# A change to a kernel

A Trainium2 kernel in Tile for eight cores. Each change is traced through the code before it is run; then its result is given, and at the end why.

## The inputs

From the reference program:

~~~python
kernel_name = 'mk_prb_d1_jaxref_r4_628b53'
~~~

The reference program's inputs, by name, type and shape, before any split over the cores:

~~~text
L0_attn_x: bfloat16 [4, 1024, 512]
L0_attn_Wq: bfloat16 [512, 512]
L0_attn_bq: bfloat16 [512]
L0_attn_Wk: bfloat16 [512, 512]
L0_attn_bk: bfloat16 [512]
L0_attn_Wv: bfloat16 [512, 512]
L0_attn_bv: bfloat16 [512]
L0_attn_Wo: bfloat16 [512, 512]
L0_attn_bo: bfloat16 [512]
L0_ffn_gate_w: bfloat16 [8, 512]
L0_ffn_w1: bfloat16 [8, 704, 512]
L0_ffn_w2: bfloat16 [8, 512, 352]
~~~

## The kernel

This version passes the check below.

~~~python
import contextlib
import numpy as np
import ml_dtypes
import concourse.bass as bass
from concourse import mybir
from concourse.libnrt import PhysicalAddress
from concourse.masks import make_identity
from concourse.replica_groups import get_dma_mask_from_physical, logical_to_physical_core_id
BF = mybir.dt.bfloat16
F32 = mybir.dt.float32
I32 = mybir.dt.int32
U32 = mybir.dt.uint32
I16 = mybir.dt.int16
AF = mybir.ActivationFunctionType
ALU = mybir.AluOpType
AX = mybir.AxisListType
CAP = 176
NS = 8 * CAP
SCALE = 1.0 / np.sqrt(32.0)
def input_shard_spec():
    return {
        "L0_attn_x": (("core_a", "core_b"), None, None),
        "L0_attn_Wq": ("hbm", None),
        "L0_attn_Wk": ("hbm", None),
        "L0_attn_Wv": ("hbm", None),
        "L0_attn_bq": ("hbm",),
        "L0_attn_bk": ("hbm",),
        "L0_attn_bv": ("hbm",),
    }
def _tables():
    bf = ml_dtypes.bfloat16
    pos = np.arange(1024)
    cq = np.zeros((128, 1024), np.float32)
    ck = np.zeros((128, 1024), np.float32)
    sel = np.zeros((2, 128, 9, 32), np.float32)
    cq[24] = 1.0
    ck[0] = (pos // 128) * 128
    ck[1] = pos % 128
    ck[2] = 1.0
    for j, src in enumerate([0, 1, 0, 1, 2, 2, 2, 2, 2, 2]):
        sel[:, src, 8, j] = 1.0
    for r in range(16):
        cq[25 + r] = np.where(r > pos // 64, -128.0, 0.0)
        ck[3 + r] = (pos // 64 == r) * 1.0
        sel[:, 25 + r, 0:8, 10 + r] = 1.0
        sel[:, 3 + r, 8, 10 + r] = 1.0
    for h in range(8):
        s = 2.0 ** (-0.5 * (h + 1))
        rem = -(s * pos.astype(np.float64))
        for j in range(3):
            piece = rem.astype(np.float32).astype(bf)
            cq[3 * h + j] = piece.astype(np.float32)
            rem = rem - piece.astype(np.float64)
        sh = np.float32(s).astype(bf).astype(np.float64)
        sl = np.float32(s - sh).astype(bf).astype(np.float64)
        for hf in range(2):
            f = 2.0 ** (-4 * hf)
            sel[hf, 24, h, 0:2] = sh * f
            sel[hf, 24, h, 2:4] = sl * f
            for j in range(3):
                sel[hf, 3 * h + j, h, 4 + j] = f
    return cq.astype(bf), ck.astype(bf), sel.reshape(2, 128, 288).astype(bf)
def _target(arm, r):
    rank = arm.logical % 8
    phys = logical_to_physical_core_id(arm.logical - rank + r)
    pa = PhysicalAddress.from_phys(phys)
    mask = get_dma_mask_from_physical(arm.pa.phys, phys)
    return dict(pid=pa.pnc, routing_id=pa.rid, dma_engine_mask=mask), bin(mask).count("1")
def kernel(tc, ins, outs):
    nc = tc.nc
    out = outs[0]
    x = ins["L0_attn_x"][0]
    w1 = ins["L0_ffn_w1"]
    w2 = ins["L0_ffn_w2"]
    cq_np, ck_np, sel_np = _tables()
    cq_d = nc.inline_tensor(cq_np, name="tab_cq")
    ck_d = nc.inline_tensor(ck_np, name="tab_ck")
    sel_d = nc.inline_tensor(sel_np, name="tab_sel")
    par_np = np.zeros((128, 4), np.float32)
    odd = (np.arange(128) // 32) % 2
    for ab in range(2):
        par_np[:, ab] = odd == ab
        par_np[:, 2 + ab] = np.where(odd == ab, SCALE, 1.0)
    par_d = nc.inline_tensor(par_np, name="tab_par")
    pid = nc.partition_id()
    hf = pid % 2
    fh = (pid + 1) % 2
    ET = mybir.EngineType
    with (
        tc.sbuf_pool(name="cst", bufs=1) as cst,
        tc.sbuf_pool(name="wk2", bufs=2) as wk2,
        tc.sbuf_pool(name="wk4", bufs=4) as wk4,
        tc.psum_pool(name="psS", bufs=2) as psS,
        tc.psum_pool(name="psO", bufs=1) as psO,
        tc.psum_pool(name="psM", bufs=3) as psM,
        tc.tile_pool(name="dr", bufs=1, space=bass.MemoryType.DRAM) as dr,
        contextlib.ExitStack() as ctx,
    ):
        ctx.enter_context(tc.manual_schedule())
        elym = tc.sbuf_pool(name="ely", bufs=1)
        ely = elym.__enter__()
        wsrc = cst.tile([128, 512], BF, name="wsrc")
        nc.vector.memset(wsrc[:], 0.0)
        gw = ely.tile([8, 512], BF, name="gw")
        nc.gpsimd.dma_start(out=gw[:], in_=ins["L0_ffn_gate_w"][:, :])
        xa = ely.tile([128, 8, 512], BF, name="xa")
        xv = x.rearrange("(i h p) e -> p h i e", h=2, p=128)
        nc.sync.dma_start(out=xa[:, 0:2].unsqueeze(1), in_=xv[:, bass.ds(hf, 1), 0:2])
        nc.scalar.dma_start(out=xa[:, 2:4].unsqueeze(1), in_=xv[:, bass.ds(hf, 1), 2:4])
        nc.sync.dma_start(out=xa[:, 4:6].unsqueeze(1), in_=xv[:, bass.ds(fh, 1), 0:2])
        nc.scalar.dma_start(out=xa[:, 6:8].unsqueeze(1), in_=xv[:, bass.ds(fh, 1), 2:4])
        wT = {}
        for nm in ("Wk", "Wq", "Wv"):
            wT[nm] = ely.tile([128, 4, 256], BF, name=f"{nm}T")
            nc.sync.dma_start_transpose(out=wT[nm][:], in_=ins[f"L0_attn_{nm}"][:, :])
        xe_d = dr.tile([3 * NS, 512], BF, name="xe_d")
        y_d = dr.tile([3 * NS, 512], BF, name="y_d")
        epst = cst.tile([128, 1], F32, name="epst")
        nc.vector.memset(epst[:], 1e-5)
        dmy = cst.tile([128, 1], F32, name="dmy")
        nc.scalar.activation(dmy[:], epst[:], AF.Sqrt)
        onesb = ely.tile([128, 128], BF, name="onesb")
        nc.vector.memset(onesb[:], 1.0)
        idt = cst.tile([128, 128], BF, name="idt")
        make_identity(nc, idt[:])
        bqk = ely.tile([128, 2, 2], BF, name="bqk")
        for w, nm in enumerate(("bq", "bk")):
            nc.gpsimd.dma_start(out=bqk[:, w, :], in_=ins[f"L0_attn_{nm}"].rearrange("(g p) -> p g", p=128))
        bvb = ely.tile([128, 256], BF, name="bvb")
        nc.gpsimd.dma_start(out=bvb[:], in_=ins["L0_attn_bv"].rearrange("(o d) -> o d", o=1).broadcast_to([128, 256]))
        bob = ely.tile([128, 512], BF, name="bob")
        nc.gpsimd.dma_start(out=bob[:], in_=ins["L0_attn_bo"].rearrange("(o d) -> o d", o=1).broadcast_to([128, 512]))
        ltri = ely.tile([128, 128], BF, name="ltri")
        cmask = cst.tile([128, 128], BF, name="cmask")
        nc.gpsimd.affine_select(out=ltri[:], in_=onesb[:], pattern=[[1, 128]], compare_op=ALU.is_gt, fill=0.0, base=0, channel_multiplier=-1)
        nc.gpsimd.affine_select(out=cmask[:], in_=onesb[:], pattern=[[1, 128]], compare_op=ALU.is_ge, fill=0.0, base=0, channel_multiplier=-1)
        iota8 = cst.tile([128, 8], F32, name="iota8")
        nc.gpsimd.iota(iota8[:], pattern=[[1, 8]], base=0, channel_multiplier=0, allow_small_or_imprecise_dtypes=True)
        V = cst.tile([128, 8, 8, 64], BF, name="V")
        nc.gpsimd.memset(V[:, :, :, 32:64], 0.0)
        nc.gpsimd.memset(V[:, :, :, 32:33], 1.0)
        ck = ely.tile([128, 1024], BF, name="ck")
        cq = ely.tile([128, 1024], BF, name="cq")
        nc.vector.memset(ck[:], 0.0)
        nc.vector.memset(cq[:], 0.0)
        par = cst.tile([128, 4], F32, name="par")
        nc.scalar.dma_start(out=par[:], in_=par_d[:, :])
        sel = ely.tile([128, 288], BF, name="sel")
        nc.scalar.dma_start(out=sel[:].unsqueeze(1), in_=sel_d.rearrange("h p c -> p h c")[:, bass.ds(hf, 1)])
        nc.scalar.dma_start(out=ck[0:32, :], in_=ck_d[0:32, :])
        nc.scalar.dma_start(out=cq[0:48, :], in_=cq_d[0:48, :])
        nc.sync.dma_start(out=xe_d[0:NS, :].rearrange("(p r) e -> p r e", p=128), in_=wsrc[:].unsqueeze(1).to_broadcast([128, 11, 512]))
        def warm(n):
            wp = psS.tile([128, 2, 512], F32, name="wm", tag="S")
            for _ in range(n):
                nc.tensor.matmul(wp[:, 0, :], lhsT=wsrc[:, 0:128], rhs=wsrc[:], start=True, stop=True)
        w1T = [None] * 8
        w2T = [None] * 8
        xeT = [None] * 8
        def load_expert(e):
            a = cst.tile([128, 4, 704], BF, name=f"w1T{e}")
            nc.sync.dma_start_transpose(out=a[:], in_=w1[e])
            b = cst.tile([128, 3, 512], BF, name=f"w2T{e}")
            if e < 7:
                v = w2.rearrange("e h i -> (e h i)")
                v = bass.AP(v.tensor, e * 512 * 352, [[352, 512], [1, 384]])
                nc.sync.dma_start_transpose(out=b[:], in_=v)
            else:
                nc.sync.dma_start_transpose(out=b[:, 0:2, :], in_=w2[e][:, 0:256])
                nc.sync.dma_start_transpose(out=b[:, 2:3, :], in_=w2[e][:, 224:352])
                nc.gpsimd.memset(b[0:32, 2, :], 0.0)
            w1T[e], w2T[e] = a, b
        def load_xe(e):
            a = cst.tile([128, 4, CAP], BF, name=f"xeT{e}")
            nc.sync.dma_start_transpose(out=a[:], in_=xe_d[CAP * e : CAP * e + CAP, :])
            xeT[e] = a
        for e in range(3):
            load_expert(e)
        warm(7)
        gps = psM.tile([128, 4, 8], BF, name="gps", tag="M")
        for k in range(4):
            nc.tensor.transpose(gps[:, k, :], gw[:, 128 * k : 128 * k + 128], idt[0:8, 0:8])
        st = ely.tile([128, 8, 6], F32, name="st")
        mv = ely.tile([128, 8, 2], F32, name="mv")
        rstd = cst.tile([128, 8], F32, name="rstd")
        xn = cst.tile([128, 8, 512], BF, name="xn")
        xoT = ely.tile([128, 4, 512], BF, name="xoT")
        def stats(*ts):
            for t in ts:
                nc.vector.bn_stats(st[:, t, :], xa[:, t, :])
            for t in ts:
                nc.vector.bn_aggr(mv[:, t, :], st[:, t, :])
        def norm_dve(*ts):
            for t in ts:
                nc.vector.tensor_scalar(out=xn[:, t, :], in0=xa[:, t, :], scalar1=mv[:, t, 0:1], scalar2=rstd[:, t : t + 1], op0=ALU.subtract, op1=ALU.mult)
        xnT = [cst.tile([128, 4, 2, 2, 128], BF, name=f"xnT{c}") for c in range(2)]
        def xn_transpose(t, copy):
            i = t % 4
            tp = psM.tile([128, 4, 128], BF, name="tp", tag="M")
            for k in range(4):
                nc.tensor.transpose(tp[:, k, :], xn[:, t, 128 * k : 128 * k + 128], idt[:])
            copy(xnT[i // 2][:, :, i % 2, bass.ds(hf if t < 4 else fh, 1), :], tp[:].unsqueeze(2))
        def xo_transpose(t):
            tp = psM.tile([128, 4, 128], BF, name="tp", tag="M")
            for k in range(4):
                nc.tensor.transpose(tp[:, k, :], xa[:, t, 128 * k : 128 * k + 128], idt[:])
            nc.scalar.copy(xoT[:, :, 128 * t : 128 * t + 128], tp[:])
        xo_transpose(0)
        xo_transpose(1)
        stats(0, 1)
        g0 = ely.tile([128, 4, 8], BF, name="g0")
        nc.vector.tensor_copy(g0[:], gps[:])
        gsp = psM.tile([128, 8], F32, name="gsp", tag="M")
        for k in range(4):
            nc.tensor.matmul(gsp[:], lhsT=onesb[:], rhs=g0[:, k, :], start=k == 0, stop=k == 3)
        gmean = ely.tile([128, 8], F32, name="gmean")
        nc.vector.tensor_scalar(out=gmean[:], in0=gsp[:], scalar1=1.0 / 512, scalar2=None, op0=ALU.mult)
        gcf = ely.tile([128, 4, 8], F32, name="gcf")
        nc.vector.tensor_tensor(gcf[:], g0[:], gmean[:].unsqueeze(1).to_broadcast([128, 4, 8]), op=ALU.subtract)
        gT = ely.tile([128, 4, 16], BF, name="gT")
        nc.vector.tensor_copy(gT[:, :, 0:8], gcf[:])
        nc.vector.tensor_tensor(gT[:, :, 8:16], gcf[:], gT[:, :, 0:8], op=ALU.subtract)
        xo_transpose(2)
        xo_transpose(3)
        stats(2, 3)
        nc.scalar.activation(rstd[:, 0:4], mv[:, 0:4, 1], AF.Sqrt, bias=epst[:], scale=1.0)
        lps = psM.tile([128, 4, 16], F32, name="lps", tag="M")
        for t in range(4):
            for k in range(4):
                nc.tensor.matmul(lps[:, t, :], lhsT=xoT[:, k, 128 * t : 128 * t + 128], rhs=gT[:, k, :], start=k == 0, stop=k == 3)
        warm(4)
        stats(4)
        nc.vector.reciprocal(rstd[:, 0:4], rstd[:, 0:4])
        norm_dve(0, 1, 2, 3)
        for t in range(4):
            xn_transpose(t, nc.scalar.copy)
        warm(6)
        stats(5, 6, 7)
        nc.scalar.activation(rstd[:, 4:8], mv[:, 4:8, 1], AF.Sqrt, bias=epst[:], scale=1.0)
        nc.scalar.activation(dmy[:], dmy[:], AF.Exp)
        nc.vector.reciprocal(rstd[:, 4:8], rstd[:, 4:8])
        norm_dve(4, 5, 6, 7)
        xn_transpose(4, nc.vector.tensor_copy)
        xn_transpose(5, nc.vector.tensor_copy)
        xn_transpose(6, nc.scalar.copy)
        xn_transpose(7, nc.scalar.copy)
        lg2 = ely.tile([128, 4, 16], F32, name="lg2")
        nc.vector.tensor_copy(lg2[:], lps[:])
        lg = ely.tile([128, 4, 8], F32, name="lg")
        nc.vector.tensor_tensor(lg[:], lg2[:, :, 0:8], lg2[:, :, 8:16], op=ALU.add)
        mx = cst.tile([128, 4, 8], F32, name="mx")
        mi = ely.tile([128, 4, 8], U32, name="mi")
        for t in range(4):
            nc.vector.max(mx[:, t, :], lg[:, t, :])
        for t in range(4):
            nc.vector.max_index(mi[:, t, :], mx[:, t, :], lg[:, t, :])
        ef = ely.tile([128, 4, 2], F32, name="ef")
        nc.vector.tensor_copy(ef[:], mi[:, :, 0:2])
        msk = ely.tile([128, 2, 4, 8], F32, name="msk")
        for j in range(2):
            nc.vector.tensor_tensor(msk[:, j], iota8[:].unsqueeze(1).to_broadcast([128, 4, 8]), ef[:, :, j : j + 1].to_broadcast([128, 4, 8]), op=ALU.is_equal)
        mb = ely.tile([128, 4, 8], BF, name="mb")
        nc.vector.tensor_tensor(mb[:], msk[:, 0], msk[:, 1], op=ALU.add)
        bqkf = ely.tile([128, 2, 2, 2], F32, name="bqkf")
        for w in range(2):
            for ab in range(2):
                pc = 2 + ab if w == 0 else ab
                nc.gpsimd.tensor_scalar(out=bqkf[:, w, ab, :], in0=bqk[:, w, :], scalar1=par[:, pc : pc + 1], scalar2=par[:, ab : ab + 1], op0=ALU.mult, op1=ALU.mult)
        QT = [cst.tile([128, 2, 1024], BF, name=f"QT{g}") for g in range(2)]
        KT = [cst.tile([128, 2, 1024], BF, name=f"KT{g}") for g in range(2)]
        def proj_mm(nm, g, half, wide=False):
            ctab = ck if nm == "Wk" else cq
            cs = slice(512 * half, 512 * half + 512)
            xh = xnT[half][:].rearrange("p k i h c -> p k (i h c)")
            if wide:
                pw = psS.tile([128, 2, 512], F32, name="pqw", tag="S")
                ps = [pw[:, 0, :], pw[:, 1, :]]
            else:
                ps = [psM.tile([128, 512], F32, name="pqk", tag="M")[:] for _ in range(2)]
            for k in range(4):
                for j in range(4):
                    nc.tensor.matmul(ps[j % 2][32 * j : 32 * j + 32, :], lhsT=wT[nm][:, k, 128 * g + 32 * j : 128 * g + 32 * j + 32], rhs=xh[:, k, :], start=k == 0, stop=k == 3, tile_position=(0, 32 * j))
            for j in range(4):
                ar = 32 * (j ^ 1)
                hsel = 4 * g + j if nm == "Wq" else 8
                nc.tensor.matmul(ps[j % 2][ar : ar + 32, :], lhsT=sel[:, 32 * hsel : 32 * hsel + 32], rhs=ctab[:, cs], start=True, stop=True, tile_position=(0, ar))
            return ps
        def proj_evict(ps, nm, g, half):
            cs = slice(512 * half, 512 * half + 512)
            for ab in range(2):
                if nm == "Wq":
                    nc.scalar.activation(QT[g][:, ab, cs], ps[ab], AF.Identity, bias=bqkf[:, 0, ab, g : g + 1], scale=par[:, 2 + ab : 3 + ab])
                else:
                    nc.vector.tensor_scalar(out=KT[g][:, ab, cs], in0=ps[ab], scalar1=bqkf[:, 1, ab, g : g + 1], scalar2=None, op0=ALU.add)
        def proj_chunk(nm, g, half):
            proj_evict(proj_mm(nm, g, half), nm, g, half)
        def v_chunk(t):
            ps = psM.tile([128, 256], F32, name="pv", tag="M")
            xh = xnT[t // 4][:].rearrange("p k i h c -> p k (i h c)")
            for k in range(4):
                nc.tensor.matmul(ps[:], lhsT=xh[:, k, 128 * (t % 4) : 128 * (t % 4) + 128], rhs=wT["Wv"][:, k, :], start=k == 0, stop=k == 3)
            nc.vector.tensor_tensor(V[:, t, :, 0:32], ps[:].rearrange("p (h d) -> p h d", h=8), bvb[:].rearrange("p (h d) -> p h d", h=8), op=ALU.add)
        pk = proj_mm("Wk", 0, 0, wide=True)
        pps = psM.tile([128, 4, 8], F32, name="pps", tag="M")
        for t in range(4):
            for s in range(t):
                nc.tensor.matmul(pps[:, t, :], lhsT=onesb[:], rhs=mb[:, s, :], start=s == 0, stop=False)
            nc.tensor.matmul(pps[:, t, :], lhsT=ltri[:], rhs=mb[:, t, :], start=t == 0, stop=True)
        pq = proj_mm("Wq", 0, 1, wide=True)
        pos = ely.tile([128, 2, 4, 8], F32, name="pos")
        for j in range(2):
            nc.vector.tensor_tensor(pos[:, j], msk[:, j], pps[:], op=ALU.mult)
        pj = ely.tile([128, 2, 4], F32, name="pj")
        nc.vector.reduce_sum(pj[:], pos[:], axis=AX.X)
        ov = ely.tile([128, 2, 4], F32, name="ov")
        row = ely.tile([128, 2, 4], F32, name="row")
        rowi = cst.tile([128, 2, 4], I32, name="rowi")
        nc.vector.scalar_tensor_tensor(out=row[:], in0=ef[:].rearrange("p t j -> p j t"), scalar=float(CAP), in1=pj[:], op0=ALU.mult, op1=ALU.add)
        for c in (CAP, 2 * CAP):
            nc.vector.tensor_scalar(out=ov[:], in0=pj[:], scalar1=float(c), scalar2=float(NS - CAP), op0=ALU.is_ge, op1=ALU.mult)
            nc.vector.tensor_tensor(row[:], row[:], ov[:], op=ALU.add)
        nc.vector.tensor_copy(rowi[:], row[:])
        proj_evict(pk, "Wk", 0, 0)
        scat = []
        for t in range(4):
            for j in range(2):
                si = nc.gpsimd.indirect_dma_start(out=xe_d[:], out_offset=bass.IndirectOffsetOnAxis(ap=rowi[:, j, t : t + 1], axis=0), in_=xn[:, t, :], in_offset=None)
                for p_ in scat:
                    tc.declare_no_dep(si.ins, p_.ins, reason="slot rows are distinct")
                scat.append(si)
        wts = cst.tile([128, 2, 4], F32, name="wts")
        ee = cst.tile([128, 4], F32, name="ee")
        nc.vector.tensor_tensor(ee[:], mx[:, :, 1], mx[:, :, 0], op=ALU.subtract)
        nc.vector.tensor_tensor(ee[:], ee[:], rstd[:, 0:4], op=ALU.mult)
        nc.scalar.activation(ee[:], ee[:], AF.Exp)
        proj_evict(pq, "Wq", 0, 1)
        xb = cst.tile([128, 4, 512], F32, name="xb")
        nc.gpsimd.tensor_tensor(xb[:], xa[:, 0:4], bob[:].unsqueeze(1).to_broadcast([128, 4, 512]), op=ALU.add)
        O2 = cst.tile([128, 8, 256], BF, name="O2")
        WoT = cst.tile([128, 4, 512], BF, name="WoT")
        hbuf = {}
        def expert_chunk(e, c):
            if c == 0:
                hbuf[e] = wk2.tile([128, 3, CAP], BF, name="h")
            h = hbuf[e]
            w3 = 96 if e < 7 else 128
            if c < 3:
                c0 = (0, 128, 352 - w3)[c]
                n = (128, 128, w3)[c]
                gu = psM.tile([128, 2, CAP], F32, name="gu", tag="M")
                for v in range(2):
                    for k in range(4):
                        nc.tensor.matmul(gu[0:n, v, :], lhsT=w1T[e][:, k, 352 * v + c0 : 352 * v + c0 + n], rhs=xeT[e][:, k, :], start=k == 0, stop=k == 3)
                th = wk4.tile([128, CAP], BF, name="th")
                nc.scalar.activation(th[0:n], gu[0:n, 0, :], AF.Tanh, scale=0.5)
                def rest():
                    ga = wk4.tile([128, CAP], BF, name="ga")
                    nc.vector.scalar_tensor_tensor(out=ga[0:n], in0=th[0:n], scalar=1.0, in1=gu[0:n, 0, :], op0=ALU.add, op1=ALU.mult)
                    nc.vector.tensor_tensor(h[0:n, c, :], ga[0:n], gu[0:n, 1, :], op=ALU.mult)
                rest()
                return
            for q in range(2):
                yp = psM.tile([88, 512], F32, name="yp", tag="M")
                for m in range(3):
                    n = 128 if m < 2 else w3
                    nc.tensor.matmul(yp[:], lhsT=h[0:n, m, 88 * q : 88 * q + 88], rhs=w2T[e][0:n, m, :], start=m == 0, stop=m == 2)
                ys = wk4.tile([88, 512], BF, name="ys", tag="row")
                if q == 0:
                    nc.vector.tensor_copy(ys[:], yp[:])
                else:
                    nc.scalar.copy(ys[:], yp[:])
                nc.sync.dma_start(out=y_d[CAP * e + 88 * q : CAP * e + 88 * q + 88, :], in_=ys[:])
        BLK = [(512, 512), (256, 256), (0, 256)]
        units = []
        for qb, (b0, bn) in enumerate(BLK):
            for hp in range(4):
                if qb == 0:
                    us = [[(kt, 0, 0)] for kt in range(5)] + [[(5, 128, 0), (7, 384, 384)], [(6, 256, 0)]]
                elif qb == 1:
                    us = [[(0, 0, 0), (1, 0, 256)], [(2, 0, 0), (3, 128, 256)]]
                else:
                    us = [[(0, 0, 0), (1, 128, 256)]]
                for n, u in enumerate(us):
                    units.append((qb, hp, n == 0, n == len(us) - 1, u))
        pts, ops_, obs = {}, {}, {}
        def emit_s(un):
            qb, hp, first, last, pieces = units[un]
            g, ab = hp // 2, hp % 2
            sp = psS.tile([128, 2, 512], F32, name="sp", tag="S")
            w = 0
            b0, bn = BLK[qb]
            for kt, q0, col in pieces:
                nq = bn - q0
                w = col + nq
                for j in range(2):
                    rows = slice(64 * j, 64 * j + 64)
                    nc.tensor.matmul(sp[:, j, col : col + nq], lhsT=KT[g][rows, ab, 128 * kt : 128 * kt + 128], rhs=QT[g][rows, ab, b0 + q0 : b0 + bn], start=True, stop=True)
            pt = wk4.tile([128, 2, 512], BF, name="pt")
            nc.scalar.activation(pt[:, :, 0:w], sp[:, :, 0:w], AF.Exp)
            pts[un] = pt
        def emit_mask(un):
            qb, hp, first, last, pieces = units[un]
            pt = pts[un]
            for kt, q0, col in pieces:
                if 128 * kt >= BLK[qb][0]:
                    nc.vector.tensor_tensor(pt[:, :, col : col + 128], pt[:, :, col : col + 128], cmask[:].unsqueeze(1).to_broadcast([128, 2, 128]), op=ALU.mult)
        def emit_pv(un):
            qb, hp, first, last, pieces = units[un]
            g, ab = hp // 2, hp % 2
            pt = pts.pop(un)
            if first:
                ops_[qb, hp] = psO.tile([128, 512], F32, name="op", tag="O")
            op = ops_[qb, hp]
            bn = BLK[qb][1]
            for pn, (kt, q0, col) in enumerate(pieces):
                for j in range(2):
                    hl = 4 * g + 2 * j + ab
                    nc.tensor.matmul(op[64 * j : 64 * j + 64, q0:bn], lhsT=V[:, kt, hl, :], rhs=pt[:, j, col : col + bn - q0], start=first and pn == 0, stop=last, tile_position=(0, 64 * j), skip_group_check=True)
            if last:
                ob = wk4.tile([128, 512], BF, name="ob")
                nc.vector.tensor_copy(ob[:, 0:bn], op[:, 0:bn])
                obs[qb, hp] = ob
        def finish(qb, hp):
            g, ab = hp // 2, hp % 2
            ob = obs.pop((qb, hp))
            nt = BLK[qb][1] // 128
            tp = psM.tile([128, 4, 2, 64], BF, name="tpo", tag="M")
            for n in range(nt):
                o = 128 * (2 * (n % 2) + n // 2 if nt == 4 else n)
                nc.tensor.transpose(tp[:, n].rearrange("p j d -> p (j d)"), ob[:, o : o + 128], idt[:])
            rc = wk4.tile([128, 4, 2, 1], F32, name="rc")
            nc.vector.reciprocal(rc[:, 0:nt], tp[:, 0:nt, :, 32:33])
            t0 = BLK[qb][0] // 128
            ov_ = O2[:, t0 : t0 + nt].rearrange("p q (g j a d) -> p q g j a d", g=2, j=2, a=2)[:, :, g, :, ab, :]
            nc.vector.tensor_tensor(ov_, tp[:, 0:nt, :, 0:32], rc[:, 0:nt].to_broadcast([128, nt, 2, 32]), op=ALU.mult)
        def gather_y(t):
            for j in range(2):
                nc.gpsimd.indirect_dma_start(out=xn[:, 2 * t + j, :], out_offset=None, in_=y_d[:], in_offset=bass.IndirectOffsetOnAxis(ap=rowi[:, j, t : t + 1], axis=0))
        def exchange(qb):
            n = BLK[qb][1] // 256
            t0 = BLK[qb][0] // 128
            for arm in tc.SwitchCoreId([ET.Pool], n=128):
                rank = arm.logical % 8
                h = rank % 2
                for dst, par_ in ((rank ^ 1, 1 - h), (rank, h)):
                    kw, _ = _target(arm, dst)
                    dst_ap = Ox[qb][:, h].rearrange("p i d -> p (i d)")
                    cc.remote_dma(dst_ap, O2[:, t0 + n * par_ : t0 + n * par_ + n].rearrange("p i d -> p (i d)"), remote_sem=cc.sems[4 + qb], **kw)
            cc.wait_inc(cc.sems[4 + qb], 32, acquire=[Ox[qb][:]])
        def project(i):
            tp = psM.tile([128, 4, 128], BF, name="tp", tag="M")
            for k in range(4):
                nc.tensor.transpose(tp[:, k, :], Ox[max(0, 2 - i)][:, k // 2, max(0, i - 2), 128 * (k % 2) : 128 * (k % 2) + 128], idt[:])
            oT = wk2.tile([128, 4, 128], BF, name="oT")
            nc.scalar.copy(oT[:], tp[:])
            wp = psM.tile([128, 512], F32, name="wp", tag="M")
            for j in range(2):
                nc.tensor.matmul(wp[:], lhsT=dg[:, j, i, :], rhs=xn[:, 2 * i + j, :], start=j == 0, stop=False)
            for k in range(4):
                nc.tensor.matmul(wp[:], lhsT=oT[:, k, :], rhs=WoT[:, k, :], start=False, stop=k == 3)
            nc.vector.tensor_tensor(res[:, i, :], wp[:], xb[:, i, :], op=ALU.add)
        def send(i):
            for arm in tc.SwitchCoreId([ET.Pool], n=128):
                rank = arm.logical % 8
                kw, n = _target(arm, 0)
                cc.remote_dma(fin[:, i, rank, :], res[:, i, :], remote_sem=cc.sems[i], **kw)
        def store(i):
            for arm in tc.SwitchCoreId([ET.Pool, ET.SP], n=128):
                rank = arm.logical % 8
                if rank == 0:
                    tot = sum(bin(get_dma_mask_from_physical(logical_to_physical_core_id(arm.logical + r), arm.pa.phys)).count("1") for r in range(8))
                    cc.wait_inc(cc.sems[i], tot, acquire=[fin[:, i]])
                    for h in range(2):
                        ov_ = out.rearrange("b (i h p) e -> p i h b e", i=4, h=2)[:, i, h]
                        nc.sync.dma_start(out=ov_, in_=fin[:, i].rearrange("p (b h) e -> p h b e", h=2)[:, h])
        NP = len(units) // 2
        order = [(e, c) for e in range(8) for c in range(3)]
        chunks = []
        for n, ec in enumerate(order):
            chunks.append(("e",) + ec)
            if n >= 4 and (n - 4) % 3 == 0:
                chunks.append(("e", (n - 4) // 3, 3))
        chunks.append(("e", 7, 3))
        assert len(chunks) == 32
        plan = {n: [] for n in range(NP)}
        plan[0] = [("p", "Wk", 0, 1), ("v", 4), ("v", 5)]
        plan[1] = [("v", 6), ("v", 7), ("p", "Wk", 1, 0)]
        plan[2] = [("p", "Wq", 1, 1), ("p", "Wk", 1, 1)]
        plan[3] = [("p", "Wq", 0, 0)]
        plan[4] = [("p", "Wq", 1, 0)]
        for n, k in zip(range(3, 14), (2, 2, 3, 3, 3, 3, 3, 3, 3, 3, 4)):
            for _ in range(k):
                plan[n].append(chunks.pop(0))
        def run(c):
            {"p": proj_chunk, "e": expert_chunk, "v": v_chunk}[c[0]](*c[1:])
        def attn_pair(n, pend):
            ch = plan[n]
            a, b = 2 * n, 2 * n + 1
            if n + 1 < NP:
                emit_s(a + 2)
                emit_s(b + 2)
            emit_pv(a)
            if units[b][2]:
                for c in ch[:1]:
                    run(c)
                ch = ch[1:]
            emit_pv(b)
            for c in ch[:1]:
                run(c)
            for qb, hp in pend:
                finish(qb, hp)
                if hp == 3:
                    exchange(qb)
            for c in ch[1:]:
                run(c)
            if n + 1 < NP:
                emit_mask(a + 2)
                emit_mask(b + 2)
            return [units[un][0:2] for un in (a, b) if units[un][3]]
        emit_s(0)
        emit_s(1)
        nc.vector.tensor_scalar(out=wts[:, 0], in0=ee[:], scalar1=1.0, scalar2=2.0, op0=ALU.add, op1=ALU.mult)
        nc.vector.reciprocal(wts[:, 0], wts[:, 0])
        nc.vector.tensor_tensor(wts[:, 1], wts[:, 0], ee[:], op=ALU.mult)
        dg = cst.tile([128, 2, 4, 128], BF, name="dg")
        for t in range(4):
            v_chunk(t)
        emit_mask(0)
        emit_mask(1)
        pend = []
        for n in range(NP):
            if n == 0:
                load_xe(0)
                load_xe(1)
                load_xe(2)
                load_expert(3)
                load_xe(3)
            if 1 <= n < 5:
                load_expert(n + 3)
                load_xe(n + 3)
            if n == 5:
                nc.sync.dma_start_transpose(out=WoT[:], in_=ins["L0_attn_Wo"][:, :])
                elym.__exit__(None, None, None)
                late = ctx.enter_context(tc.sbuf_pool(name="late", bufs=1))
                Ox = [late.tile([128, 2, bn // 256, 256], BF, name=f"Ox{n_}") for n_, (_, bn) in enumerate(BLK)]
                res = late.tile([128, 4, 512], BF, name="res")
                fin = late.tile([128, 4, 8, 512], BF, name="fin")
                cc = ctx.enter_context(tc.collective(replica_groups=[list(range(8))], shared_outs=[o[:] for o in Ox] + [fin[:]], sems=7))
            pend = attn_pair(n, pend)
            if n == 14:
                for t in (3, 2, 1, 0):
                    gather_y(t)
            if n in (16, 17):
                project(19 - n)
                send(19 - n)
            if n == 18:
                store(3)
                store(2)
                project(1)
                send(1)
            if 5 <= n < 9:
                for j in range(2):
                    nc.vector.tensor_scalar(out=dg[:, j, n - 5, :], in0=idt[:], scalar1=wts[:, j, n - 5 : n - 4], scalar2=None, op0=ALU.mult)
        for qb, hp in pend:
            finish(qb, hp)
            if hp == 3:
                exchange(qb)
        store(1)
        warm(8)
        project(0)
        send(0)
        store(0)
~~~

## The check

Each version is built for the chip and then run in the instruction-level simulator with its race detector on. The run must end, and the outputs must be finite and agree with the reference within bounds. A version can fail by a data race, a semaphore race, a deadlock, NaN or inf, wrong values, a read of memory that it has not written, or a refusal by the build. The simulator fills memory that was never written with NaN and refuses most reads of bytes that still belong to an earlier tile. Tile gives a tile its slot at its first write; tiles of one tag take their slots in the order in which the code first writes them, while other ready work may be reordered; a deadlock over slots is found when the kernel is built.

## Change 1, to the kernel above

~~~diff
--- before.py
+++ after.py
@@ -91,7 +91,7 @@
         tc.sbuf_pool(name="wk2", bufs=2) as wk2,
         tc.sbuf_pool(name="wk4", bufs=4) as wk4,
         tc.psum_pool(name="psS", bufs=2) as psS,
-        tc.psum_pool(name="psO", bufs=1) as psO,
+        tc.psum_pool(name="psO", bufs=2) as psO,
         tc.psum_pool(name="psM", bufs=3) as psM,
         tc.tile_pool(name="dr", bufs=1, space=bass.MemoryType.DRAM) as dr,
         contextlib.ExitStack() as ctx,
@@ -106,8 +106,8 @@
         xa = ely.tile([128, 8, 512], BF, name="xa")
         xv = x.rearrange("(i h p) e -> p h i e", h=2, p=128)
         nc.sync.dma_start(out=xa[:, 0:2].unsqueeze(1), in_=xv[:, bass.ds(hf, 1), 0:2])
-        nc.scalar.dma_start(out=xa[:, 2:4].unsqueeze(1), in_=xv[:, bass.ds(hf, 1), 2:4])
-        nc.sync.dma_start(out=xa[:, 4:6].unsqueeze(1), in_=xv[:, bass.ds(fh, 1), 0:2])
+        nc.scalar.dma_start(out=xa[:, 4:6].unsqueeze(1), in_=xv[:, bass.ds(fh, 1), 0:2])
+        nc.sync.dma_start(out=xa[:, 2:4].unsqueeze(1), in_=xv[:, bass.ds(hf, 1), 2:4])
         nc.scalar.dma_start(out=xa[:, 6:8].unsqueeze(1), in_=xv[:, bass.ds(fh, 1), 2:4])
         wT = {}
         for nm in ("Wk", "Wq", "Wv"):
@@ -205,62 +205,43 @@
             for k in range(4):
                 nc.tensor.transpose(tp[:, k, :], xa[:, t, 128 * k : 128 * k + 128], idt[:])
             nc.scalar.copy(xoT[:, :, 128 * t : 128 * t + 128], tp[:])
+        def inv_std(o):
+            v = mv[:].rearrange("p (s i) c -> p s i c", s=2)[:, :, o : o + 2, 1]
+            r = rstd[:].rearrange("p (s i) -> p s i", s=2)[:, :, o : o + 2]
+            nc.scalar.activation(r, v, AF.Sqrt, bias=epst[:], scale=1.0)
+            return r
         xo_transpose(0)
         xo_transpose(1)
         stats(0, 1)
+        stats(4, 5)
+        r_ = inv_std(0)
         g0 = ely.tile([128, 4, 8], BF, name="g0")
         nc.vector.tensor_copy(g0[:], gps[:])
+        nc.vector.reciprocal(r_, r_)
+        norm_dve(0, 4, 1, 5)
+        warm(6)
         gsp = psM.tile([128, 8], F32, name="gsp", tag="M")
         for k in range(4):
             nc.tensor.matmul(gsp[:], lhsT=onesb[:], rhs=g0[:, k, :], start=k == 0, stop=k == 3)
         gmean = ely.tile([128, 8], F32, name="gmean")
         nc.vector.tensor_scalar(out=gmean[:], in0=gsp[:], scalar1=1.0 / 512, scalar2=None, op0=ALU.mult)
+        xn_transpose(0, nc.scalar.copy)
+        xn_transpose(4, nc.scalar.copy)
+        xn_transpose(1, nc.vector.tensor_copy)
+        xn_transpose(5, nc.vector.tensor_copy)
         gcf = ely.tile([128, 4, 8], F32, name="gcf")
         nc.vector.tensor_tensor(gcf[:], g0[:], gmean[:].unsqueeze(1).to_broadcast([128, 4, 8]), op=ALU.subtract)
         gT = ely.tile([128, 4, 16], BF, name="gT")
         nc.vector.tensor_copy(gT[:, :, 0:8], gcf[:])
         nc.vector.tensor_tensor(gT[:, :, 8:16], gcf[:], gT[:, :, 0:8], op=ALU.subtract)
+        stats(2, 3)
+        stats(6, 7)
         xo_transpose(2)
         xo_transpose(3)
-        stats(2, 3)
-        nc.scalar.activation(rstd[:, 0:4], mv[:, 0:4, 1], AF.Sqrt, bias=epst[:], scale=1.0)
-        lps = psM.tile([128, 4, 16], F32, name="lps", tag="M")
-        for t in range(4):
-            for k in range(4):
-                nc.tensor.matmul(lps[:, t, :], lhsT=xoT[:, k, 128 * t : 128 * t + 128], rhs=gT[:, k, :], start=k == 0, stop=k == 3)
-        warm(4)
-        stats(4)
-        nc.vector.reciprocal(rstd[:, 0:4], rstd[:, 0:4])
-        norm_dve(0, 1, 2, 3)
-        for t in range(4):
-            xn_transpose(t, nc.scalar.copy)
-        warm(6)
-        stats(5, 6, 7)
-        nc.scalar.activation(rstd[:, 4:8], mv[:, 4:8, 1], AF.Sqrt, bias=epst[:], scale=1.0)
+        r_ = inv_std(2)
         nc.scalar.activation(dmy[:], dmy[:], AF.Exp)
-        nc.vector.reciprocal(rstd[:, 4:8], rstd[:, 4:8])
-        norm_dve(4, 5, 6, 7)
-        xn_transpose(4, nc.vector.tensor_copy)
-        xn_transpose(5, nc.vector.tensor_copy)
-        xn_transpose(6, nc.scalar.copy)
-        xn_transpose(7, nc.scalar.copy)
-        lg2 = ely.tile([128, 4, 16], F32, name="lg2")
-        nc.vector.tensor_copy(lg2[:], lps[:])
-        lg = ely.tile([128, 4, 8], F32, name="lg")
-        nc.vector.tensor_tensor(lg[:], lg2[:, :, 0:8], lg2[:, :, 8:16], op=ALU.add)
-        mx = cst.tile([128, 4, 8], F32, name="mx")
-        mi = ely.tile([128, 4, 8], U32, name="mi")
-        for t in range(4):
-            nc.vector.max(mx[:, t, :], lg[:, t, :])
-        for t in range(4):
-            nc.vector.max_index(mi[:, t, :], mx[:, t, :], lg[:, t, :])
-        ef = ely.tile([128, 4, 2], F32, name="ef")
-        nc.vector.tensor_copy(ef[:], mi[:, :, 0:2])
-        msk = ely.tile([128, 2, 4, 8], F32, name="msk")
-        for j in range(2):
-            nc.vector.tensor_tensor(msk[:, j], iota8[:].unsqueeze(1).to_broadcast([128, 4, 8]), ef[:, :, j : j + 1].to_broadcast([128, 4, 8]), op=ALU.is_equal)
-        mb = ely.tile([128, 4, 8], BF, name="mb")
-        nc.vector.tensor_tensor(mb[:], msk[:, 0], msk[:, 1], op=ALU.add)
+        nc.vector.reciprocal(r_, r_)
+        norm_dve(2, 3, 6, 7)
         bqkf = ely.tile([128, 2, 2, 2], F32, name="bqkf")
         for w in range(2):
             for ab in range(2):
@@ -301,12 +282,39 @@
                 nc.tensor.matmul(ps[:], lhsT=xh[:, k, 128 * (t % 4) : 128 * (t % 4) + 128], rhs=wT["Wv"][:, k, :], start=k == 0, stop=k == 3)
             nc.vector.tensor_tensor(V[:, t, :, 0:32], ps[:].rearrange("p (h d) -> p h d", h=8), bvb[:].rearrange("p (h d) -> p h d", h=8), op=ALU.add)
         pk = proj_mm("Wk", 0, 0, wide=True)
+        pq = proj_mm("Wq", 0, 0, wide=True)
+        proj_evict(pk, "Wk", 0, 0)
+        proj_evict(pq, "Wq", 0, 0)
+        lps = psM.tile([128, 4, 16], F32, name="lps", tag="M")
+        for t in range(4):
+            for k in range(4):
+                nc.tensor.matmul(lps[:, t, :], lhsT=xoT[:, k, 128 * t : 128 * t + 128], rhs=gT[:, k, :], start=k == 0, stop=k == 3)
+        lg2 = ely.tile([128, 4, 16], F32, name="lg2")
+        nc.vector.tensor_copy(lg2[:], lps[:])
+        lg = ely.tile([128, 4, 8], F32, name="lg")
+        nc.vector.tensor_tensor(lg[:], lg2[:, :, 0:8], lg2[:, :, 8:16], op=ALU.add)
+        mx = cst.tile([128, 4, 8], F32, name="mx")
+        mi = ely.tile([128, 4, 8], U32, name="mi")
+        for t in range(4):
+            nc.vector.max(mx[:, t, :], lg[:, t, :])
+        for t in range(4):
+            nc.vector.max_index(mi[:, t, :], mx[:, t, :], lg[:, t, :])
+        ef = ely.tile([128, 4, 2], F32, name="ef")
+        nc.vector.tensor_copy(ef[:], mi[:, :, 0:2])
+        msk = ely.tile([128, 2, 4, 8], F32, name="msk")
+        for j in range(2):
+            nc.vector.tensor_tensor(msk[:, j], iota8[:].unsqueeze(1).to_broadcast([128, 4, 8]), ef[:, :, j : j + 1].to_broadcast([128, 4, 8]), op=ALU.is_equal)
+        mb = ely.tile([128, 4, 8], BF, name="mb")
+        nc.vector.tensor_tensor(mb[:], msk[:, 0], msk[:, 1], op=ALU.add)
+        v_chunk(0)
+        v_chunk(1)
+        xn_transpose(2, nc.scalar.copy)
+        xn_transpose(6, nc.scalar.copy)
         pps = psM.tile([128, 4, 8], F32, name="pps", tag="M")
         for t in range(4):
             for s in range(t):
                 nc.tensor.matmul(pps[:, t, :], lhsT=onesb[:], rhs=mb[:, s, :], start=s == 0, stop=False)
             nc.tensor.matmul(pps[:, t, :], lhsT=ltri[:], rhs=mb[:, t, :], start=t == 0, stop=True)
-        pq = proj_mm("Wq", 0, 1, wide=True)
         pos = ely.tile([128, 2, 4, 8], F32, name="pos")
         for j in range(2):
             nc.vector.tensor_tensor(pos[:, j], msk[:, j], pps[:], op=ALU.mult)
@@ -320,7 +328,6 @@
             nc.vector.tensor_scalar(out=ov[:], in0=pj[:], scalar1=float(c), scalar2=float(NS - CAP), op0=ALU.is_ge, op1=ALU.mult)
             nc.vector.tensor_tensor(row[:], row[:], ov[:], op=ALU.add)
         nc.vector.tensor_copy(rowi[:], row[:])
-        proj_evict(pk, "Wk", 0, 0)
         scat = []
         for t in range(4):
             for j in range(2):
@@ -333,7 +340,6 @@
         nc.vector.tensor_tensor(ee[:], mx[:, :, 1], mx[:, :, 0], op=ALU.subtract)
         nc.vector.tensor_tensor(ee[:], ee[:], rstd[:, 0:4], op=ALU.mult)
         nc.scalar.activation(ee[:], ee[:], AF.Exp)
-        proj_evict(pq, "Wq", 0, 1)
         xb = cst.tile([128, 4, 512], F32, name="xb")
         nc.gpsimd.tensor_tensor(xb[:], xa[:, 0:4], bob[:].unsqueeze(1).to_broadcast([128, 4, 512]), op=ALU.add)
         O2 = cst.tile([128, 8, 256], BF, name="O2")
@@ -370,16 +376,12 @@
                 else:
                     nc.scalar.copy(ys[:], yp[:])
                 nc.sync.dma_start(out=y_d[CAP * e + 88 * q : CAP * e + 88 * q + 88, :], in_=ys[:])
-        BLK = [(512, 512), (256, 256), (0, 256)]
+        BLK = [(256, 256), (512, 256), (768, 256), (0, 256)]
         units = []
         for qb, (b0, bn) in enumerate(BLK):
             for hp in range(4):
-                if qb == 0:
-                    us = [[(kt, 0, 0)] for kt in range(5)] + [[(5, 128, 0), (7, 384, 384)], [(6, 256, 0)]]
-                elif qb == 1:
-                    us = [[(0, 0, 0), (1, 0, 256)], [(2, 0, 0), (3, 128, 256)]]
-                else:
-                    us = [[(0, 0, 0), (1, 128, 256)]]
+                kq = b0 // 128
+                us = [[(kt, 0, 0), (kt + 1, 0, 256)] for kt in range(0, kq, 2)] + [[(kq, 0, 0), (kq + 1, 128, 256)]]
                 for n, u in enumerate(us):
                     units.append((qb, hp, n == 0, n == len(us) - 1, u))
         pts, ops_, obs = {}, {}, {}
@@ -409,7 +411,7 @@
             g, ab = hp // 2, hp % 2
             pt = pts.pop(un)
             if first:
-                ops_[qb, hp] = psO.tile([128, 512], F32, name="op", tag="O")
+                ops_[qb, hp] = psO.tile([128, 256], F32, name="op", tag="O")
             op = ops_[qb, hp]
             bn = BLK[qb][1]
             for pn, (kt, q0, col) in enumerate(pieces):
@@ -417,18 +419,18 @@
                     hl = 4 * g + 2 * j + ab
                     nc.tensor.matmul(op[64 * j : 64 * j + 64, q0:bn], lhsT=V[:, kt, hl, :], rhs=pt[:, j, col : col + bn - q0], start=first and pn == 0, stop=last, tile_position=(0, 64 * j), skip_group_check=True)
             if last:
-                ob = wk4.tile([128, 512], BF, name="ob")
+                ob = wk4.tile([128, 256], BF, name="ob")
                 nc.vector.tensor_copy(ob[:, 0:bn], op[:, 0:bn])
                 obs[qb, hp] = ob
         def finish(qb, hp):
             g, ab = hp // 2, hp % 2
             ob = obs.pop((qb, hp))
             nt = BLK[qb][1] // 128
-            tp = psM.tile([128, 4, 2, 64], BF, name="tpo", tag="M")
+            tp = psM.tile([128, 2, 2, 64], BF, name="tpo", tag="M")
             for n in range(nt):
-                o = 128 * (2 * (n % 2) + n // 2 if nt == 4 else n)
+                o = 128 * n
                 nc.tensor.transpose(tp[:, n].rearrange("p j d -> p (j d)"), ob[:, o : o + 128], idt[:])
-            rc = wk4.tile([128, 4, 2, 1], F32, name="rc")
+            rc = wk4.tile([128, 2, 2, 1], F32, name="rc")
             nc.vector.reciprocal(rc[:, 0:nt], tp[:, 0:nt, :, 32:33])
             t0 = BLK[qb][0] // 128
             ov_ = O2[:, t0 : t0 + nt].rearrange("p q (g j a d) -> p q g j a d", g=2, j=2, a=2)[:, :, g, :, ab, :]
@@ -450,7 +452,7 @@
         def project(i):
             tp = psM.tile([128, 4, 128], BF, name="tp", tag="M")
             for k in range(4):
-                nc.tensor.transpose(tp[:, k, :], Ox[max(0, 2 - i)][:, k // 2, max(0, i - 2), 128 * (k % 2) : 128 * (k % 2) + 128], idt[:])
+                nc.tensor.transpose(tp[:, k, :], Ox[(i - 1) % 4][:, k // 2, 0, 128 * (k % 2) : 128 * (k % 2) + 128], idt[:])
             oT = wk2.tile([128, 4, 128], BF, name="oT")
             nc.scalar.copy(oT[:], tp[:])
             wp = psM.tile([128, 512], F32, name="wp", tag="M")
@@ -483,14 +485,17 @@
         chunks.append(("e", 7, 3))
         assert len(chunks) == 32
         plan = {n: [] for n in range(NP)}
-        plan[0] = [("p", "Wk", 0, 1), ("v", 4), ("v", 5)]
-        plan[1] = [("v", 6), ("v", 7), ("p", "Wk", 1, 0)]
-        plan[2] = [("p", "Wq", 1, 1), ("p", "Wk", 1, 1)]
-        plan[3] = [("p", "Wq", 0, 0)]
-        plan[4] = [("p", "Wq", 1, 0)]
-        for n, k in zip(range(3, 14), (2, 2, 3, 3, 3, 3, 3, 3, 3, 3, 4)):
+        plan[0] = [("p", "Wk", 1, 0), ("p", "Wq", 1, 0)]
+        plan[1] = [("v", 2), ("v", 3)]
+        plan[2] = [("p", "Wq", 0, 1)]
+        plan[3] = [("p", "Wk", 0, 1), ("v", 4), ("v", 5)]
+        plan[4] = [("p", "Wq", 1, 1)]
+        plan[5] = [("p", "Wk", 1, 1), ("v", 6)]
+        plan[6] = [("v", 7)]
+        for n, k in zip(range(5, 15), (1, 2, 3, 3, 3, 4, 4, 4, 4, 4)):
             for _ in range(k):
                 plan[n].append(chunks.pop(0))
+        assert not chunks
         def run(c):
             {"p": proj_chunk, "e": expert_chunk, "v": v_chunk}[c[0]](*c[1:])
         def attn_pair(n, pend):
@@ -509,7 +514,7 @@
                 run(c)
             for qb, hp in pend:
                 finish(qb, hp)
-                if hp == 3:
+                if hp == 3 and qb:
                     exchange(qb)
             for c in ch[1:]:
                 run(c)
@@ -523,8 +528,8 @@
         nc.vector.reciprocal(wts[:, 0], wts[:, 0])
         nc.vector.tensor_tensor(wts[:, 1], wts[:, 0], ee[:], op=ALU.mult)
         dg = cst.tile([128, 2, 4, 128], BF, name="dg")
-        for t in range(4):
-            v_chunk(t)
+        xn_transpose(3, nc.scalar.copy)
+        xn_transpose(7, nc.scalar.copy)
         emit_mask(0)
         emit_mask(1)
         pend = []
@@ -538,26 +543,27 @@
             if 1 <= n < 5:
                 load_expert(n + 3)
                 load_xe(n + 3)
-            if n == 5:
+            if n == 7:
                 nc.sync.dma_start_transpose(out=WoT[:], in_=ins["L0_attn_Wo"][:, :])
                 elym.__exit__(None, None, None)
                 late = ctx.enter_context(tc.sbuf_pool(name="late", bufs=1))
                 Ox = [late.tile([128, 2, bn // 256, 256], BF, name=f"Ox{n_}") for n_, (_, bn) in enumerate(BLK)]
                 res = late.tile([128, 4, 512], BF, name="res")
                 fin = late.tile([128, 4, 8, 512], BF, name="fin")
-                cc = ctx.enter_context(tc.collective(replica_groups=[list(range(8))], shared_outs=[o[:] for o in Ox] + [fin[:]], sems=7))
+                cc = ctx.enter_context(tc.collective(replica_groups=[list(range(8))], shared_outs=[o[:] for o in Ox] + [fin[:]], sems=8))
             pend = attn_pair(n, pend)
+            if n == 7:
+                exchange(0)
             if n == 14:
-                for t in (3, 2, 1, 0):
+                for t in (1, 2, 3, 0):
                     gather_y(t)
-            if n in (16, 17):
-                project(19 - n)
-                send(19 - n)
-            if n == 18:
-                store(3)
-                store(2)
+            if n == 17:
                 project(1)
                 send(1)
+            if n == 18:
+                project(2)
+                send(2)
+                store(1)
             if 5 <= n < 9:
                 for j in range(2):
                     nc.vector.tensor_scalar(out=dg[:, j, n - 5, :], in0=idt[:], scalar1=wts[:, j, n - 5 : n - 4], scalar2=None, op0=ALU.mult)
@@ -565,8 +571,11 @@
             finish(qb, hp)
             if hp == 3:
                 exchange(qb)
-        store(1)
-        warm(8)
+        project(3)
+        send(3)
+        store(2)
+        warm(4)
         project(0)
         send(0)
+        store(3)
         store(0)
~~~

### Trace

1. Inventory, in diff order.
 - `psO` goes from `bufs=1` to `bufs=2` (tag "O").
 - The two middle `xa` loads swap queues.
 - New `inv_std` works on strided `mv`/`rstd` views. Stats, norms and transposes are reordered so tiles 0, 4, 1, 5 come first.
 - The gate chain moves after the projections `Wk 0 0` and `Wq 0 0`. `v_chunk(0)`, `v_chunk(1)` and transposes 2 and 6 are placed before `pps`.
 - `BLK` becomes four blocks of 256 and `units` is regenerated. `op`, `ob`, `tpo` and `rc` shrink.
 - `project` indexes `Ox[(i - 1) % 4]`.
 - `plan` is rewritten. The loop of four `v_chunk` calls is replaced by transposes 3 and 7.
 - The `ely` close moves to n == 7. There are four `Ox` tiles and `sems=8`. Exchange, gather, project, send and store are reordered.

2. PSUM banks.
 - Tag "S" holds `wm`, `pqw` and `sp`, each `[128, 2, 512]` F32. That is 4096 B, so 2 banks each, and two slots take 4 banks.
 - Tag "M" has three slots. Its largest tiles are `pqk`, `yp` and `wp`, each 512 F32 = 2048 B = 1 bank. `gu` is 2 * 176 * 4 = 1408 B and also fits one bank. This takes 3 banks.
 - Tag "O" was one slot of `[128, 512]` F32, 1 bank, for a total of 4 + 3 + 1 = 8.
 - It is now two slots of `[128, 256]` F32, 1024 B each.

3. Could the two 1024 B slots share the last bank?
 - Tile pads a PSUM tile to one bank, and two live tiles never share one. Tag "O" therefore costs 2 banks.
 - The sum is 4 + 2 + 3 = 9. The Trainium skill's PSUM page gives 8 banks of 2 KiB per partition, 16 KiB in all; 9 padded banks are 18 KiB.
 - All three pools are opened in the same `with` and stay open to the end, so none gives space back to another. The diff leaves `psS bufs=2` and `psM bufs=3` alone.
 - Only packing at byte granularity would fit, since 8192 + 2048 + 6144 = 16384 B. The stated padding excludes that. This is a finding: no PSUM space.

4. `xa` loads. The four DMAs still cover 0:2, 2:4, 4:6 and 6:8, with the same `hf`/`fh` sources. `stats(4, 5)` and `xo_transpose(2)` depend on their slices through Tile. Nothing is lost.

5. `inv_std(0)`.
 - The view `(s i)` with s=2 gives columns 0, 1, 4, 5, whose `mv` values come from `stats(0, 1)` and `stats(4, 5)`.
 - `inv_std(2)` gives 2, 3, 6, 7 after their stats. Each reciprocal goes through the same `r_`.
 - `ee` reads `rstd[:, 0:4]` after both. Written in time.

6. First projections.
 - `xn_transpose(t)` writes `xnT[(t % 4) // 2]`, so t = 0, 4, 1, 5 fill all of `xnT[0]` before `proj_mm("Wk", 0, 0)`.
 - `pk` and `pq` take the two "S" slots, and both are evicted before `emit_s(0)`.
 - In tag "M", `gsp` follows `gps`, `tp`, `tp` and needs one of their slots, such as that of `gps`. That slot is released by the `g0` copy, which the vector queue reaches without needing `gsp`. No cycle.

7. Units.
 - Block 0 has `kq = 2`: unit 0 is `[(0,0,0),(1,0,256)]`, and unit 1 is `[(2,0,0),(3,128,256)]`, last.
 - Per-head unit counts are 2, 3, 4, 1, so 8 + 12 + 16 + 4 = 40 units and NP = 20.

8. K and Q supply.
 - Pair 1 emits unit 4 (hp 2, g = 1), needing `Wk 1 0` and `Wq 1 0`, which are in plan[0].
 - Pair 3 emits unit 8 and needs `Wq 0 1`, from plan[2].
 - Pair 4 emits unit 10 (kt 4, 5), supplied by `Wk 0 1` in plan[3].
 - Unit 14 in pair 6 has `Wq 1 1` from plan[4]. Unit 16 in pair 7 has `Wk 1 1` from plan[5]. All are in time.

9. V supply. Is V[2] and V[3] written before pair 0?
 - `attn_pair(0)` runs `emit_pv(0)`, then the chunk `("p", "Wk", 1, 0)`, then `emit_pv(1)`, whose `lhsT=V[:, kt, hl, :]` has kt = 2 and 3.
 - Writers so far are `v_chunk(0)` and `v_chunk(1)`, plus the memset of columns 32:64.
 - The old `for t in range(4): v_chunk(t)` is gone, and `("v", 2), ("v", 3)` stand in plan[1]. Columns 0:32 of V[2] and V[3] are read before any write in code order. The later write only becomes a write after the read.
 - This is a second fault: a read of unwritten memory, met only if the kernel builds.

10. Later V tiles. `emit_pv(10)` in pair 5 needs V[4] and V[5], supplied in plan[3]. V[6] comes in plan[5] and V[7] in plan[6], before block 2 starts at unit 20. Good.

11. Expert chunks. The counts 1+2+3+3+3+4*5 = 32 over n = 5..14 match `len(chunks) == 32`, so `assert not chunks` holds. All `y_d` writes precede `gather_y` at n == 14.

12. `ely` close. The last readers of `wT`, `sel`, `ck`, `cq` and `bvb` are in plan[4] to plan[6], before n == 7. The `Ox` bytes are 4 * 1024 = 4096, against 2048 + 1024 + 1024 before, so they are equal.

13. Exchange.
 - `sems[4 + qb]` reaches 7, inside `sems=8`.
 - The heads of block 0 are finished by pair 4, and `exchange(0)` follows pair 7, after `cc` exists. The guard `hp == 3 and qb` prevents the earlier call.
 - `project(i)` for i = 1, 2, 3, 0 reads `Ox[0]`, `Ox[1]`, `Ox[2]`, `Ox[3]`, matching the blocks at 256, 512, 768 and 0. Block 1 finishes in pair 10 and block 2 in pair 18, before their projects.

14. Weighing. Two faults stand. The PSUM sum of 9 banks against 8 is met at allocation, before any instruction runs. The missing V[2] and V[3] would be met in the simulator at the first head of block 0. The doubt lies in whether half-bank tiles really are padded; if they were packed, the unwritten read would take over. The forecast is that the build refuses the kernel for lack of PSUM space.

Verdict before the run: the build refuses it (chance of passing: 3 in 100).

### Result

The version was refused by the build.

~~~text
ValueError: Not enough space for pool "psM" with 6 kb per partition, max_allocated=0 in MemoryType.PSUM. There was 2 banks left
Pool allocated at kernel.py:106
~~~

## Trying a fix

Steps 2 and 3 found it: psS takes 4 banks and psO with `bufs=2` takes 2, so psM's 6 kb, 3 banks, meets "2 banks left". One bank must go; psO keeps every M slot. Step 9's unwritten V[2] and V[3] also need `v_chunk` before `emit_pv(1)`.

~~~diff
--- before.py
+++ after.py
@@ -92,5 +92,5 @@
         tc.sbuf_pool(name="wk4", bufs=4) as wk4,
         tc.psum_pool(name="psS", bufs=2) as psS,
-        tc.psum_pool(name="psO", bufs=2) as psO,
+        tc.psum_pool(name="psO", bufs=1) as psO,
         tc.psum_pool(name="psM", bufs=3) as psM,
         tc.tile_pool(name="dr", bufs=1, space=bass.MemoryType.DRAM) as dr,
@@ -487,5 +487,4 @@
         plan = {n: [] for n in range(NP)}
         plan[0] = [("p", "Wk", 1, 0), ("p", "Wq", 1, 0)]
-        plan[1] = [("v", 2), ("v", 3)]
         plan[2] = [("p", "Wq", 0, 1)]
         plan[3] = [("p", "Wk", 0, 1), ("v", 4), ("v", 5)]
@@ -529,4 +528,6 @@
         nc.vector.tensor_tensor(wts[:, 1], wts[:, 0], ee[:], op=ALU.mult)
         dg = cst.tile([128, 2, 4, 128], BF, name="dg")
+        v_chunk(2)
+        v_chunk(3)
         xn_transpose(3, nc.scalar.copy)
         xn_transpose(7, nc.scalar.copy)
~~~

The pools now take 4 + 1 + 3 = 8 banks. Each head's `op` is copied to `ob` before the next head's first write, so one O slot cannot deadlock. Of the `xnT` tiles, `v_chunk(2)` and `v_chunk(3)` read only `xnT[0]`, complete by then, and each M tile is read before the third later one. The remaining risk is a hidden fault in the moved exchange or stores, which is the smaller weight. Chance of passing: 83 in 100.

The patched version passed the check.

The pass confirms that the eight-bank layout builds and that the two parts of the patch together run clean in the check; it was not run on a chip. The patch cures the bank overflow, and its `psO` part adds no ordering beyond the kernel's former single O slot. It gives up the second slot, so a head's first PV matmul waits for the previous head's `ob` copy. The `v_chunk` move was not run alone, so the need for it is unproven by a run. `psM` with two slots would also fit the banks, untried.

## Why change 1 failed

Every slot of every open PSUM pool counts in whole 2 KiB banks, because Tile pads a PSUM tile to one bank, and the sum must stay within the eight banks per partition that the Trainium skill's PSUM page gives. Before the change, `psO` with `bufs=1` kept the sum at 4 + 1 + 3 = 8. For V, a reader must come after its writer in code order; the old loop of four `v_chunk` calls before the pair loop ensured that for V[0] to V[3].

On a chip. The build refuses this version, so no program exists and nothing reaches a chip.

The trace in hindsight. Step 3 decided the case, and the result settles the doubt of step 14: half-bank tiles are not packed. Steps 7, 11 and 12 hold in their recounts of units, expert chunks and `Ox` bytes. One detail of step 9 is false: `attn_pair` runs a chunk between its two `emit_pv` calls only when `units[b][2]` is true, and unit 1 is not the first of its head, so `("p", "Wk", 1, 0)` runs after `emit_pv(1)`. The conclusion of step 9 does not depend on that order. Its second fault, columns 0:32 of V[2] and V[3] read in pair 0 before `v_chunk(2)` and `v_chunk(3)`, follows from the code but no run showed it; the patched version does not have it.

To carry over. When a change alters `bufs` or a tile's size in a PSUM pool, count every slot in whole 2 KiB banks over all open PSUM pools, since even a 1024 B tile costs a full bank.
